# Node phase gating reworked: SiLU moved to ScalarE, the sigmoid gate expressed through tanh with halved vector weights

A Trainium2 kernel in raw Bass, reviewed for correctness before it was run.

## The reference

~~~python
import numpy as np
import jax
import jax.numpy as jnp
def _softmax(x, axis=-1):
    return jax.nn.softmax(x, axis=axis)
def _gelu(x):
    return jax.nn.gelu(x, approximate=True)
def _silu(x):
    return jax.nn.silu(x)
def _sigmoid(x):
    return jax.nn.sigmoid(x)
def _layernorm(x, axis=-1, eps=1e-05):
    m = jnp.mean(x, axis=axis, keepdims=True)
    v = jnp.var(x, axis=axis, keepdims=True)
    return (x - m) / jnp.sqrt(v + eps)
def _scatter_add(tgt, idx, src, axis=0):
    return tgt.at[idx].add(src)
def _segment_sum(src, seg, n):
    return jax.ops.segment_sum(src, seg, n)
kernel_name = 'mk_gnn_preln_d1_gnn_r64_586c95'
def setup_inputs(seed: int=0):
    np.random.seed(seed)
    _w = jnp.asarray
    def _rec_inputs():
        import jax
        import jax.numpy as jnp
        _gk = jax.random.key(seed)
        x = -0.0009044 + 1 * jax.random.normal(jax.random.fold_in(_gk, 1), (100000, 160), jnp.float32)
        src = jax.random.randint(jax.random.fold_in(_gk, 2), (25000,), 0, 100000, jnp.int32)
        dst = jnp.minimum((100000 * jax.random.uniform(jax.random.fold_in(_gk, 3), (25000,)) ** 2.0).astype(jnp.int32), 99999)
        _o = jnp.argsort(dst, stable=True)
        src = src[_o]
        dst = dst[_o]
        edge_attr_3 = 0.00047201 + 1.00023 * jax.random.normal(jax.random.fold_in(_gk, 11), (25000, 3), jnp.float32)
        edge_attr_64 = 0.000279952 + 1.00013 * jax.random.normal(jax.random.fold_in(_gk, 12), (25000, 64), jnp.float32)
        return (x, src, dst, edge_attr_3, edge_attr_64)
    x, src, dst, edge_attr_3, edge_attr_64 = _rec_inputs()
    def _L0_gnn_setup():
        import jax, jax.numpy as jnp
        import numpy as np
        N_NODES = 10000
        N_EDGES = 5000
        MUL0, MUL1 = (64, 32)
        EDGE_DIM = 64
        W_NUMEL = 224
        DENOM = 32.0
        SQRT3 = 3.0 ** 0.5
        INV_SQRT3 = 1.0 / SQRT3
        INV_SQRT2 = 2.0 ** (-0.5)
        def _forward(node_feature, edge_attr, edge_feature, W_skip0, W_skip1, W_nl0, W_nl1, W_fc1, W_fc2, W_out_s, W_out_v, edge_index):
            N = node_feature.shape[0]
            E = edge_attr.shape[0]
            s = node_feature[:, :MUL0]
            v = node_feature[:, MUL0:].reshape(N, MUL1, 3)
            skip_s = s @ W_skip0
            skip_v = jnp.einsum('nmi,mk->nki', v, W_skip1)
            s = s @ W_nl0
            v = jnp.einsum('nmi,mk->nki', v, W_nl1)
            rhat = edge_attr / jnp.linalg.norm(edge_attr, axis=-1, keepdims=True)
            sh1 = SQRT3 * rhat
            w = jax.nn.relu(edge_feature @ W_fc1) @ W_fc2
            w0, w1, w2, w3, w4 = jnp.split(w, [64, 128, 160, 192], axis=-1)
            src, dst = (edge_index[0], edge_index[1])
            xs = s[dst]
            xv = v[dst]
            out0a = w0 * xs
            out0b = w3 * (jnp.einsum('emi,ei->em', xv, sh1) * INV_SQRT3)
            out1a = (w1 * xs)[:, :, None] * sh1[:, None, :]
            out1b = w2[:, :, None] * xv
            out1c = w4[:, :, None] * (jnp.cross(xv, sh1[:, None, :]) * INV_SQRT2)
            tp = jnp.concatenate([out0a, out0b, out1a.reshape(E, -1), out1b.reshape(E, -1), out1c.reshape(E, -1)], axis=-1)
            agg = jax.ops.segment_sum(tp, src, num_segments=N) / DENOM
            agg_s = agg[:, :96]
            agg_v = agg[:, 96:].reshape(N, 128, 3)
            out_s = agg_s @ W_out_s + skip_s
            out_v = jnp.einsum('nmi,mk->nki', agg_v, W_out_v) + skip_v
            fs = jax.nn.silu(out_s[:, :MUL0])
            gate = jax.nn.sigmoid(out_s[:, MUL0:MUL0 + 32])
            gv = gate[:, :, None] * out_v
            return jnp.concatenate([fs, gv.reshape(N, -1)], axis=-1)
        key = jax.random.key(seed)
        ks = jax.random.split(key, 12)
        def lin(k, fi, fo):
            return jax.random.normal(k, (fi, fo), jnp.float32) / np.float32(np.sqrt(fi))
        return {'node_feature': jax.random.normal(ks[0], (N_NODES, MUL0 + 3 * MUL1), jnp.float32), 'edge_attr': jax.random.normal(ks[1], (N_EDGES, 3), jnp.float32), 'edge_feature': jax.random.normal(ks[2], (N_EDGES, EDGE_DIM), jnp.float32), 'W_skip0': lin(ks[3], MUL0, 96), 'W_skip1': lin(ks[4], MUL1, 32), 'W_nl0': lin(ks[5], MUL0, MUL0), 'W_nl1': lin(ks[6], MUL1, MUL1), 'W_fc1': lin(ks[7], EDGE_DIM, 64), 'W_fc2': lin(ks[8], 64, W_NUMEL), 'W_out_s': lin(ks[9], 96, 96), 'W_out_v': lin(ks[10], 128, 32), 'edge_index': jax.random.randint(ks[11], (2, N_EDGES), 0, N_NODES)}
    _L0_gnn_all = _L0_gnn_setup()
    _L0_gnn_in = {k: v for k, v in _L0_gnn_all.items() if k in ('W_skip0', 'W_skip1', 'W_nl0', 'W_nl1', 'W_fc1', 'W_fc2', 'W_out_s', 'W_out_v')}
    del _L0_gnn_all
    return {'x': x, 'src': src, 'dst': dst, 'edge_attr_3': edge_attr_3, 'edge_attr_64': edge_attr_64, 'L0_gnn_W_skip0': _L0_gnn_in['W_skip0'], 'L0_gnn_W_skip1': _L0_gnn_in['W_skip1'], 'L0_gnn_W_nl0': _L0_gnn_in['W_nl0'], 'L0_gnn_W_nl1': _L0_gnn_in['W_nl1'], 'L0_gnn_W_fc1': _L0_gnn_in['W_fc1'], 'L0_gnn_W_fc2': _L0_gnn_in['W_fc2'], 'L0_gnn_W_out_s': _L0_gnn_in['W_out_s'], 'L0_gnn_W_out_v': _L0_gnn_in['W_out_v']}
def reference(x, src, dst, edge_attr_3, edge_attr_64, L0_gnn_W_skip0, L0_gnn_W_skip1, L0_gnn_W_nl0, L0_gnn_W_nl1, L0_gnn_W_fc1, L0_gnn_W_fc2, L0_gnn_W_out_s, L0_gnn_W_out_v):
    import jax
    import jax.numpy as jnp
    def _L0_gnn_ref(node_feature, edge_attr, edge_feature, W_skip0, W_skip1, W_nl0, W_nl1, W_fc1, W_fc2, W_out_s, W_out_v, edge_index):
        import jax, jax.numpy as jnp
        import numpy as np
        N_NODES = 10000
        N_EDGES = 5000
        MUL0, MUL1 = (64, 32)
        EDGE_DIM = 64
        W_NUMEL = 224
        DENOM = 32.0
        SQRT3 = 3.0 ** 0.5
        INV_SQRT3 = 1.0 / SQRT3
        INV_SQRT2 = 2.0 ** (-0.5)
        def _forward(node_feature, edge_attr, edge_feature, W_skip0, W_skip1, W_nl0, W_nl1, W_fc1, W_fc2, W_out_s, W_out_v, edge_index):
            N = node_feature.shape[0]
            E = edge_attr.shape[0]
            s = node_feature[:, :MUL0]
            v = node_feature[:, MUL0:].reshape(N, MUL1, 3)
            skip_s = s @ W_skip0
            skip_v = jnp.einsum('nmi,mk->nki', v, W_skip1)
            s = s @ W_nl0
            v = jnp.einsum('nmi,mk->nki', v, W_nl1)
            rhat = edge_attr / jnp.linalg.norm(edge_attr, axis=-1, keepdims=True)
            sh1 = SQRT3 * rhat
            w = jax.nn.relu(edge_feature @ W_fc1) @ W_fc2
            w0, w1, w2, w3, w4 = jnp.split(w, [64, 128, 160, 192], axis=-1)
            src, dst = (edge_index[0], edge_index[1])
            xs = s[dst]
            xv = v[dst]
            out0a = w0 * xs
            out0b = w3 * (jnp.einsum('emi,ei->em', xv, sh1) * INV_SQRT3)
            out1a = (w1 * xs)[:, :, None] * sh1[:, None, :]
            out1b = w2[:, :, None] * xv
            out1c = w4[:, :, None] * (jnp.cross(xv, sh1[:, None, :]) * INV_SQRT2)
            tp = jnp.concatenate([out0a, out0b, out1a.reshape(E, -1), out1b.reshape(E, -1), out1c.reshape(E, -1)], axis=-1)
            agg = jax.ops.segment_sum(tp, src, num_segments=N) / DENOM
            agg_s = agg[:, :96]
            agg_v = agg[:, 96:].reshape(N, 128, 3)
            out_s = agg_s @ W_out_s + skip_s
            out_v = jnp.einsum('nmi,mk->nki', agg_v, W_out_v) + skip_v
            fs = jax.nn.silu(out_s[:, :MUL0])
            gate = jax.nn.sigmoid(out_s[:, MUL0:MUL0 + 32])
            gv = gate[:, :, None] * out_v
            return jnp.concatenate([fs, gv.reshape(N, -1)], axis=-1)
        return _forward(node_feature, edge_attr, edge_feature, W_skip0, W_skip1, W_nl0, W_nl1, W_fc1, W_fc2, W_out_s, W_out_v, edge_index)
    edge_index = jnp.stack([src, dst])
    h = jnp.maximum(_layernorm(x, axis=-1), 0.0)
    x = x + _L0_gnn_ref(h, edge_attr_3, edge_attr_64, L0_gnn_W_skip0, L0_gnn_W_skip1, L0_gnn_W_nl0, L0_gnn_W_nl1, L0_gnn_W_fc1, L0_gnn_W_fc2, L0_gnn_W_out_s, L0_gnn_W_out_v, edge_index)
    return x
_drawn_inputs = setup_inputs
def setup_inputs(seed=0):
    import zlib
    import numpy as np
    out = dict(_drawn_inputs(seed))
    spreads = {}
    factors = {'edge_attr_3': 8.0,
     'edge_attr_64': 8.0,
     'L0_gnn_W_nl0': 8.0,
     'L0_gnn_W_nl1': 8.0,
     'L0_gnn_W_fc1': 8.0,
     'L0_gnn_W_fc2': 8.0,
     'L0_gnn_W_out_s': 8.0,
     'L0_gnn_W_out_v': 8.0,
     'L0_gnn_W_skip0': 7.02,
     'L0_gnn_W_skip1': 28.875}
    for name, (base, spread) in spreads.items():
        noise = np.random.default_rng([zlib.crc32(name.encode()), seed]).standard_normal(out[name].shape)
        drawn = base * np.exp(spread * noise) if base else spread * noise
        out[name] = jnp.asarray(drawn.astype(out[name].dtype))
    for name, factor in factors.items():
        out[name] = (out[name] * factor).astype(out[name].dtype)
    return out
~~~

## The kernel before

This version passed the check below.

Parts that the change does not touch are left out, as marked.

~~~python
from contextlib import ExitStack
import concourse.bass as bass
from concourse import mybir
ALU = mybir.AluOpType
ACT = mybir.ActivationFunctionType
F32 = mybir.dt.float32
F16 = mybir.dt.float16
BF16 = mybir.dt.bfloat16
I32 = mybir.dt.int32
AX_X = mybir.AxisListType.X
P = 128
EPS = 1e-5
def gnn_layer(nc, x, src, dst, edge_vec, edge_feat_t, w_skip0, w_skip1, w_nl0, w_nl1,
              w_fc1, w_fc2, w_out_s, w_out_v, out):
    N, F = x.shape
    S = w_skip0.shape[0]
    V = w_skip1.shape[0]
    SG = w_skip0.shape[1]
    W = w_fc2.shape[1]
    Z = SG + 3 * V
    assert (S, V, F, SG, W) == (64, 32, 160, 96, 224)
    ET, NT = src.shape
    GE = 4
    NG = NT // GE
    EF = w_fc1.shape[0]
    assert NT % GE == 0 and NT % 8 == 0
    G = 8
    MN = P * G
    NM = -(-N // MN)
    LAST_P = (N - (NM - 1) * MN) // G
    assert N % G == 0
    BPM = G // 2
    NB = NM * BPM
    CAP = P
    MW = 200
    LOCAL, NODE = Z, Z + 1
    TP = 2 * P + 3 * V
    TS = 256
    messages = nc.dram_tensor("messages", (1 + ET * NT, MW), F32).ap()
    with ExitStack() as ctx:
        def sb(name, shape, dt=F32):
            return ctx.enter_context(nc.sbuf_tensor(name, shape, dt))
        def sem(name):
            return ctx.enter_context(nc.semaphore(name))
# ... lines 45 to 74 left out
        most_i = sb("most_i", [ET, 1], I32)
        wsk_a = sb("wsk_a", [P, SG + 2 * V])
        wsk_z = sb("wsk_z", [P, 4 * V])
        wnl_a = sb("wnl_a", [P, S + 2 * V])
        wnl_z = sb("wnl_z", [P, 4 * V])
        wfc1 = sb("wfc1", [2 * EF, 2 * EF])
        wfc2 = sb("wfc2", [2 * EF, W])
        wo_a = sb("wo_a", [P, V + SG])
        wo_b = sb("wo_b", [P, SG + 3 * V])
        wo_c = sb("wo_c", [3 * V, 3 * V])
        BR = 8
        bin_hot = sb("bin_hot", [ET, BR, NB], BF16)
# ... lines 87 to 91 left out
        D = 4
# ... lines 93 to 96 left out
        U = 4
# ... lines 98 to 103 left out
        with ExitStack() as msg_ctx:
            def sb_msg(name, shape, dt=F32):
                return msg_ctx.enter_context(nc.sbuf_tensor(name, shape, dt))
# ... lines 107 to 121 left out
            w4xv = sb_msg("w4xv", [ET, GE, 3, V])
            cr_a = sb_msg("cr_a", [ET, GE, 3, V])
            cr_b = sb_msg("cr_b", [ET, GE, 3, V])
            tpt = sb_msg("tpt", [P, 2, 3 * ET])
        RC = 10
        NC = NT // RC
        CREDIT = 2 * RC
        again = sb("again", [ET, 2, RC, MW])
        rel = sb("rel", [ET, 2, RC])
        macro_base = sb("macro_base", [ET, 1])
        iota_key = sb("iota_key", [ET, MN])
        key_hot = sb("key_hot", [ET, 2, MN])
        slot_m = sb("slot_m", [P, U, BPM], I32)
        mg = sb("mg", [P, U, BPM, MW])
        hot = sb("hot", [P, 2, BPM, 2 * P])
        off = sb("off", [P, 2 * P])
        nt_a = sb("nt_a", [P, 2, 4 * P])
        nt_z = sb("nt_z", [P, 2, P])
        sg = sb("sg", [P, 2, 4, SG])
        ob = sb("ob", [P, U, G, F])
        s_in = sem("s_in")
        s_pad = sem("s_pad")
        s_w = sem("s_w")
        s_clr = sem("s_clr")
        s_const = sem("s_const")
        s_gp_steps = sem("s_gp_steps")
        s_dve_steps = sem("s_dve_steps")
        s_tab = sem("s_tab")
        s_sqrt = sem("s_sqrt")
        s_wready = sem("s_wready")
        s_row0 = sem("s_row0")
        s_held = sem("s_held")
        b_hot = sem("b_hot")
        b_pre = sem("b_pre")
        b_rank = sem("b_rank")
        b_off = sem("b_off")
        b_slot = sem("b_slot")
# ... lines 159 to 193 left out
        class Nodes:
            def __init__(self, name):
                self.x = [sem(f"{name}_x{u}") for u in range(U)]
                self.idx = sem(f"{name}_idx")
                self.g = [sem(f"{name}_g{u}") for u in range(U)]
                self.c = sem(f"{name}_c")
                self.var = sem(f"{name}_var")
                self.pw = sem(f"{name}_pw")
                self.ln = sem(f"{name}_ln")
                self.norm = sem(f"{name}_norm")
                self.norm_d = sem(f"{name}_norm_d")
                self.t = sem(f"{name}_t")
                self.ht = sem(f"{name}_ht")
                self.hot = sem(f"{name}_hot")
                self.off = sem(f"{name}_off")
                self.hot_a = sem(f"{name}_hot_a")
                self.z = sem(f"{name}_z")
                self.sg = sem(f"{name}_sg")
                self.mul = sem(f"{name}_mul")
                self.res = sem(f"{name}_res")
                self.st = [sem(f"{name}_st{u}") for u in range(U)]
        OPEN, ROUNDS = "open", "rounds"
        main = Nodes("n")
        redo = Nodes("r")
        r_iota = sem("r_iota")
        r_key = sem("r_key")
        r_m = [sem("r_m0"), sem("r_m1")]
        r_rel = sem("r_rel")
        r_base = sem("r_base")
        r_used = sem("r_used")
        weight_loads = [(wfc2[0:EF, :], w_fc2), (wfc2[EF:2 * EF, :], w_fc2)]
        for j in range(2):
            part = slice(EF * j, EF * j + EF)
            weight_loads.append((wfc1[part, part], w_fc1))
        weight_loads += [(wo_a[0:S, V:V + SG], w_out_s[0:S, :]), (wo_a[S:2 * S, 0:V], w_out_v[0:S, :]),
                         (wo_b[3 * V:4 * V, 0:SG], w_out_s[S:S + V, :]),
                         (wsk_a[0:S, 0:SG], w_skip0), (wnl_a[0:S, 0:S], w_nl0)]
        for j in range(3):
            part = slice(V * j, V * j + V)
            weight_loads += [(wo_b[part, SG + V * j:SG + V * j + V], w_out_v[S:S + V, :]),
                             (wo_c[part, part], w_out_v[S + V:S + 2 * V, :])]
        for j in range(2):
            rows = slice(S + V * j, S + V * j + V)
            weight_loads += [(wsk_a[rows, SG + V * j:SG + V * j + V], w_skip1),
                             (wnl_a[rows, S + V * j:S + V * j + V], w_nl1)]
        for j in range(4):
            cols = slice(V * j, V * j + V)
            weight_loads += [(wsk_z[j:P:4, cols], w_skip1), (wnl_z[j:P:4, cols], w_nl1)]
        def wait(eng, s, value):
            if not (isinstance(value, int) and value <= 0):
                eng.wait_ge(s, value)
        def earlier(q, b, depth, per):
            return q // depth * per if isinstance(q, int) else (q - b) * (per // depth)
        def edge_tiles(eng, body):
# ... lines 248 to 271 left out
        def macros(eng, body):
            full = (NM - 4 - U) // U
            for i in range(U):
                body(i, i % U)
            with eng.Fori(0, full) as r:
                for u in range(U):
                    body(U * r + (U + u), u)
            for i in range(U + U * full, NM):
                body(i, i % U)
        def macro_exists(i):
            return not isinstance(i, int) or 0 <= i < NM
        with ExitStack() as psum_ctx:
            def ps(name, shape, dt=F32):
                return psum_ctx.enter_context(nc.psum_tensor(name, shape, dt))
# ... lines 286 to 303 left out
            def _(sp):
# ... lines 305 to 325 left out
                def nodes(n, every, parts=(OPEN, ROUNDS)):
# ... lines 327 to 332 left out
                    def store_o(i, u):
                        sp.wait_ge(n.res, i + 1)
                        if isinstance(i, int) and i == NM - 1:
                            rows = out[(NM - 1) * MN:N, :].rearrange("(p g) f -> p g f", g=G)
                            sp.dma_start(rows, ob[0:LAST_P, u, :, :]).then_inc(n.st[u], 16)
                        else:
                            rows = out[bass.ds(i * MN, MN), :].rearrange("(p g) f -> p g f", g=G)
                            sp.dma_start(rows, ob[:, u, :, :]).then_inc(n.st[u], 16)
                    if OPEN in parts:
                        load_x(0, 0)
# ... lines 343 to 362 left out
                    for u in range(U):
                        sp.wait_ge(n.st[u], 16 * len(range(u, NM, U)))
                nodes(main, False, (OPEN,))
                groups(sp, round_e)
# ... lines 367 to 371 left out
            def _(pool):
# ... lines 373 to 386 left out
                def rows_of(q, b):
                    wait(pool, e_x[b], earlier(q, b, D, 64))
                    pool.tensor_copy(dst_g[:, b, :], dst_i[:, bass.ds(q * GE, GE)]).then_inc(e_idx, 1)
                def gathers(q, b):
# ... lines 391 to 416 left out
                def round_e(q, b):
# ... lines 418 to 423 left out
                    if within(q - 1):
# ... lines 425 to 430 left out
                        pool.tensor_tensor(cr_a[:, :, 2, :], w4xv[:, :, 0, :],
                                           h[:, :, 1:2].to_broadcast((ET, GE, V)), ALU.mult).then_inc(e_gp, 1)
                    if isinstance(q, int) and q == NG:
                        nodes(main, False, (OPEN,))
                def nodes(n, every, parts=(OPEN, ROUNDS)):
                    def rows_of(i, u):
                        wait(pool, n.g[u], earlier(i, u, U, 64))
                        pool.tensor_copy(slot_m[:, u, :], slots_i[:, bass.ds(i * BPM, BPM)]).then_inc(n.idx, 1)
                    def fetch(i, u):
# ... lines 440 to 478 left out
            def _(dve):
# ... lines 480 to 496 left out
                link(dve.tensor_tensor(vec_d2[:], vec_sq[:, :, 0], vec_sq[:, :, 1], ALU.add))
                dve.tensor_tensor(vec_d2[:], vec_d2[:], vec_sq[:, :, 2], ALU.add).then_inc(s_tab, 1)
                dve.tensor_copy(iota_bin[:], iota_i[:, 0:NB])
                dve.tensor_copy(iota_slot[:], iota_i[:, 0:CAP])
# ... lines 501 to 509 left out
                link(dve.tensor_copy(row_no[:], row_i[:]))
                def layer_norm(rows, stat, sums, chain, base, done, meanwhile=(None, None)):
                    for t in range(rows.shape[1]):
                        last = dve.bn_stats(stat[:, t, :], rows[:, t, :])
# ... lines 514 to 516 left out
                    dve.tensor_tensor(sums[:, 1, :], stat[:, :, 2], stat[:, :, 5], ALU.add)
                    dve.tensor_tensor(sums[:, 2, :], stat[:, :, 1], stat[:, :, 4], ALU.add).then_inc(chain, 1)
                    if meanwhile[0]:
                        meanwhile[0]()
                    dve.wait_ge(chain, base + 2)
                    dve.tensor_tensor(sums[:, 3, :], sums[:, 0, :], sums[:, 0, :], ALU.mult)
                    dve.tensor_scalar(sums[:, 1, :], sums[:, 1, :], 1.0 / F, EPS, ALU.mult, ALU.add).then_inc(chain, 1)
                    if meanwhile[1]:
                        meanwhile[1]()
                    dve.wait_ge(chain, base + 3)
                    dve.scalar_tensor_tensor(out=sums[:, 4, :], in0=sums[:, 3, :], scalar=0.25,
                                             in1=sums[:, 1, :], op0=ALU.mult, op1=ALU.add).then_inc(done, 1)
                def shift(bias, sums, rstd):
                    return dve.scalar_tensor_tensor(out=bias, in0=sums[:, 2, :], scalar=-0.5, in1=rstd,
# ... lines 531 to 534 left out
                def stats_e(q, b):
                    dve.wait_ge(e_x[b], earlier(q, b, D, 64) + 64)
                    wait(dve, e_norm, q - D + 1)
                    layer_norm(xg[0:ET, b, :, :], e_stat[:, b, :, :], e_sum[:, b, :, :], e_sums, 3 * q, e_var)
                dve.memset(most[:], 0.0)
                dve.tensor_scalar(neg_tile[:], tile_no[:], -1.0, None, ALU.mult).then_inc(b_const, 1)
                def bins_of(t, k):
                    wait(dve, b_tab, t - BR + 1)
# ... lines 543 to 563 left out
                dve.scalar_tensor_tensor(out=slots_i[:], in0=p_tile, scalar=float(ET), in1=tab_row[:],
                                         op0=ALU.mult, op1=ALU.add).then_inc(b_fin, 1)
                def products(p, c):
                    w = w_sb[:, c, :, :]
                    h3 = hat[:, bass.ds(p * GE, GE), 0:3].unsqueeze(3)
                    h = hat[:, bass.ds(p * GE, GE), :]
                    dve.wait_ge(e_wsb, p + 1)
# ... lines 571 to 573 left out
                    wait(dve, e_tt, GE * (p - 1))
                    dve.tensor_tensor(w4xv[:], w[:, :, W - V:W].unsqueeze(2).to_broadcast((ET, GE, 3, V)),
                                      p_xv, ALU.mult).then_inc(e_w4xv, 1)
                    dve.tensor_tensor(xvh[:], h3.to_broadcast((ET, GE, 3, V)), p_xv, ALU.mult).then_inc(e_dot, 1)
                    dve.tensor_tensor(tp[:, c, :, 0:2 * S].rearrange("p t (j k) -> p t j k", j=2),
                                      w[:, :, 0:2 * S].rearrange("p t (j k) -> p t j k", j=2),
                                      p_xs.unsqueeze(2).to_broadcast((ET, GE, 2, S)), ALU.mult)
                    dve.tensor_tensor(tp[:, c, :, P:P + 3 * V].rearrange("p t (i k) -> p t i k", i=3),
                                      w[:, :, 2 * S:2 * S + V].unsqueeze(2).to_broadcast((ET, GE, 3, V)),
                                      p_xv, ALU.mult).then_inc(e_px, 1)
                    dve.wait_ge(e_dot, 3 * p + 1)
                    dve.tensor_tensor(dot[:, 0, :, :], xvh[:, :, 0, :], xvh[:, :, 1, :], ALU.add).then_inc(e_dot, 1)
                    dve.wait_ge(e_w4xv, p + 1)
                    dve.tensor_tensor(cr_b[:, :, 0, :], w4xv[:, :, 2, :], h[:, :, 1:2].to_broadcast((ET, GE, V)), ALU.mult)
                    dve.wait_ge(e_dot, 3 * p + 2)
                    dve.tensor_tensor(dot[:, 1, :, :], dot[:, 0, :, :], xvh[:, :, 2, :], ALU.add).then_inc(e_dot, 1)
                    dve.tensor_tensor(cr_b[:, :, 1:3, :], w4xv[:, :, 0:2, :],
                                      h[:, :, 2:4].unsqueeze(3).to_broadcast((ET, GE, 2, V)), ALU.mult).then_inc(e_cross, 1)
                    dve.wait_ge(e_dot, 3 * p + 3)
                    dve.tensor_tensor(tp[:, c, :, P + 3 * V:2 * P], dot[:, 1, :, :],
# ... lines 594 to 598 left out
                def complete(p, c):
                    h3 = hat[:, bass.ds(p * GE, GE), 0:3].unsqueeze(3).to_broadcast((ET, GE, 3, V))
                    v = msg[:, c, :, V + SG:V + Z].rearrange("p t (i k) -> p t i k", i=3)
                    dve.wait_ge(e_msb, 2 * p + 2)
                    wait(dve, e_fix, p)
                    dve.tensor_tensor(hu[:], msg[:, c, :, 0:V].unsqueeze(2).to_broadcast((ET, GE, 3, V)), h3,
                                      ALU.mult).then_inc(e_hu, 1)
                    dve.tensor_copy(msg[:, c, :, V + LOCAL:V + NODE + 1], place_of[:, bass.ds(p * GE, GE), :])
                    dve.wait_ge(e_hu, p + 1)
                    dve.tensor_tensor(v, v, hu[:], ALU.add).then_inc(e_fix, 1)
                def round_e(q, b):
                    if within(q + 1):
# ... lines 611 to 619 left out
                def nodes(n, every, parts=(OPEN, ROUNDS)):
                    def stats_n(i, u, meanwhile=(None, None)):
                        dve.wait_ge(n.x[u], earlier(i, u, U, 16) + 16)
                        wait(dve, n.norm, 2 * (i - U) + 2)
                        wait(dve, n.norm_d, 2 * (i - U) + 2)
                        layer_norm(xb[:, u, :, :], n_stat[:, u, :, :], n_sum[:, u, :, :], n.c, 3 * i, n.var,
                                   meanwhile)
                    def hot_n(i, u, bins=range(BPM - 1)):
                        if 0 in bins:
                            dve.wait_ge(n.g[u], earlier(i, u, U, 64) + 64)
                            wait(dve, n.z, 2 * (i - 2) + 2)
                        for k in bins:
                            last = dve.tensor_scalar(hot[:, u % 2, k, :], iota_local[:], mg[:, u, k, LOCAL:LOCAL + 1],
                                                     None, ALU.is_equal)
                        if BPM - 2 in bins:
                            last.then_inc(n.hot, 1)
                    def gate(i, u, h):
                        if h == 0:
                            wait(dve, n.st[u], earlier(i, u, U, 16))
                        dve.wait_ge(n.sg, 2 * i + h + 1)
                        z = q_z[h]
                        o = ob[:, u, 4 * h:4 * h + 4, :]
                        dve.tensor_tensor(o[:, :, 0:S], z[:, :, 0:S], sg[:, h, :, 0:S], ALU.mult)
                        dve.tensor_tensor(o[:, :, S:F].rearrange("p t (i k) -> p t i k", i=3),
                                          z[:, :, SG:Z].rearrange("p t (i k) -> p t i k", i=3),
                                          sg[:, h, :, S:SG].unsqueeze(2).to_broadcast((P, 4, 3, V)),
                                          ALU.mult).then_inc(n.mul, 1)
                    def residual(i, u):
                        dve.wait_ge(n.mul, 2 * i + 2)
                        dve.tensor_tensor(ob[:, u, :, :], ob[:, u, :, :], xb[:, u, :, :], ALU.add).then_inc(n.res, 1)
                    def places(i):
                        def chunk(k, b):
                            c = i * NC + k
                            dve.wait_ge(r_m[b], (c + (2 if b == 0 else 1)) // 2 * 16 if isinstance(c, int)
                                        else (c + (2 if b == 0 else 1)) * 8)
                            dve.tensor_scalar(rel[:, b, :], again[:, b, :, NODE], macro_base[:, :], None,
                                              ALU.subtract).then_inc(r_rel, 1)
                            dve.wait_ge(r_rel, c + 1)
                            for t in range(RC):
                                m = c * RC + t
                                dve.wait_ge(r_used, m - 1 + CREDIT)
                                dve.tensor_scalar(key_hot[:, t % 2, :], iota_key[:], rel[:, b, t:t + 1], None,
                                                  ALU.is_equal).then_inc(n.hot, 1)
                        chunks(dve, chunk)
                        dve.tensor_scalar(macro_base[:], macro_base[:], float(MN), None, ALU.add).then_inc(r_base, 1)
                        dve.wait_ge(r_base, i + 1)
                    def shift_n(i, u):
                        dve.wait_ge(n.pw, i + 1)
                        shift(n_bias[:, u, :], n_sum[:, u, :, :], n_rstd[:, u, :]).then_inc(n.ln, 1)
                    def norm_last(i, u):
                        wait(dve, n.t, 2 * (i - 2) + 2)
                        dve.wait_ge(n.ln, i + 1)
                        for g in (3, 7):
                            dve.tensor_scalar(nn[:, u % 2, g // 4, :, 3], xb[:, u, g, :], n_rstd[:, u, g:g + 1],
                                              n_bias[:, u, g:g + 1], ALU.mult, ALU.add).then_inc(n.norm_d, 1)
                    if OPEN in parts:
                        stats_n(0, 0)
# ... lines 677 to 683 left out
                    def round_n(i, u):
# ... lines 685 to 693 left out
                        else:
                            hots = [None, None]
                        if macro_exists(i + 2):
                            stats_n(i + 2, (u + 2) % U, hots)
# ... lines 698 to 700 left out
                                    h()
                        if every:
                            places(i)
                        gate(i, u, 0)
                    macros(dve, round_n)
                    gate(NM - 1, (NM - 1) % U, 1)
                    residual(NM - 1, (NM - 1) % U)
                dve.wait_ge(s_sqrt, 1)
                link(dve.reciprocal(vec_r[:], vec_r[:]))
                link(dve.tensor_tensor(vec_n[:, 0, :], vec_r[:], vec_d2[:], ALU.mult))
                link(dve.tensor_tensor(vec_n[:, 1, :], vec_n[:, 0, :], vec_r[:], ALU.mult))
                link(dve.tensor_scalar(vec_n[:, 0, :], vec_n[:, 1, :], -0.5, 1.5, ALU.mult, ALU.add))
                link(dve.tensor_tensor(vec_r[:], vec_r[:], vec_n[:, 0, :], ALU.mult))
                link(dve.tensor_tensor(hat[:, :, 0:3], vec[:], vec_r[:, :].unsqueeze(2).to_broadcast((ET, NT, 3)), ALU.mult))
                dve.tensor_copy(hat[:, :, 3], hat[:, :, 0]).then_inc(s_tab, 1)
                dve.wait_ge(s_tab, 2)
                dve.wait_ge(s_w, 16 * len(weight_loads))
                dve.tensor_scalar(wo_a[0:S, :], wo_a[0:S, :], 1.0 / 32.0, None, ALU.mult)
                dve.tensor_scalar(wo_a[S:2 * S, :], wo_a[S:2 * S, :], 3.0 ** 0.5 / 32.0, None, ALU.mult)
                dve.tensor_scalar(wo_b[:], wo_b[:], 1.0 / 32.0, None, ALU.mult)
                dve.tensor_scalar(wo_c[:], wo_c[:], 1.5 ** 0.5 / 32.0, None, ALU.mult).then_inc(s_wready, 1)
                groups(dve, round_e)
                nodes(main, False, (ROUNDS,))
                dve.wait_ge(b_fin, 1)
                with dve.If(dve.value_load(most_i[0:1, 0:1]) > CAP):
                    dve.wait_ge(r_iota, 1)
                    for g in range(2):
                        dve.tensor_scalar(iota_key[:, 512 * g:512 * g + 512], iota_i[0:ET, :], float(4 * g), None, ALU.add)
                    dve.memset(macro_base[:], 0.0).then_inc(r_key, 1)
                    dve.wait_ge(r_key, 1)
                    nodes(redo, True)
            @block.scalar
            def _(act):
                act.wait_ge(s_tab, 1)
                act.activation(vec_r[:], vec_d2[:], ACT.Sqrt).then_inc(s_sqrt, 1)
                def norm_e(q, b, tiles):
                    act.wait_ge(e_ln, q + 1)
                    wait(act, e_t, q - 1)
                    for t in tiles:
                        last = act.activation(hn[:, b % 2, :, t], xg[0:ET, b, t, :], ACT.Relu,
                                              bias=e_bias[:, b, t:t + 1], scale=e_rstd[:, b, t:t + 1])
                    if GE - 1 in tiles:
                        last.then_inc(e_norm, 1)
                norm_e(0, 0, range(GE))
                act.wait_ge(b_const, 1)
                def slots_of(t, k):
                    act.activation(slot_t[:, k % GE, :], off_slot[:, k % GE, :], ACT.Relu,
                                   bias=tile_no[:, bass.ds(t, 1)], scale=neg_tile[:, bass.ds(t, 1)]).then_inc(b_slot, 1)
                def tile_b(t, k):
                    wait(act, b_tab, t - GE + 1)
                    wait(act, b_off, t)
                    act.wait_ge(b_rank, t + 1)
                    act.activation(off_slot[:, k % GE, :], iota_slot[0:ET, :], ACT.Abs, bias=rank[:, k:k + 1],
                                   scale=-1.0).then_inc(b_off, 1)
                    if tile_exists(t - 1):
                        slots_of(t - 1, (k - 1) % BR)
# ... lines 757 to 761 left out
                def round_e(q, b):
# ... lines 763 to 769 left out
                    def put(p, c, j):
                        if within(p):
                            act.wait_ge(e_m, GE * p + 2 * j + 2)
                            if j == 0:
                                wait(act, e_st[c], earlier(p, c, 2, 16))
                            act.activation(msg[:, c, 2 * j:2 * j + 2, 0:V + Z], p_m, ACT.Copy).then_inc(e_msb, 1)
                    if within(q):
# ... lines 777 to 800 left out
                def nodes(n, every, parts=(OPEN, ROUNDS)):
                    def norm(i, u, h):
                        act.wait_ge(n.ln, i + 1)
                        wait(act, n.t, 2 * (i - 2) + h + 1)
                        for g in range(4 * h, 4 * h + 3):
                            last = act.activation(nn[:, u % 2, h, :, g % 4], xb[:, u, g, :], ACT.Relu,
                                                  bias=n_bias[:, u, g:g + 1], scale=n_rstd[:, u, g:g + 1])
                        last.then_inc(n.norm, 1)
                    def evacuate(i, h):
                        act.wait_ge(n.t, 2 * i + h + 1)
                        wait(act, n.z, 2 * i + h - 1)
                        act.activation(nt_a[:, h, :], q_t[h], ACT.Relu)
                        act.activation(nt_z[:, h, :], q_tz[h], ACT.Relu).then_inc(n.ht, 1)
                    def distances(i, u):
                        act.wait_ge(n.g[u], earlier(i, u, U, 64) + 64)
                        wait(act, n.hot_a, i)
                        act.activation(off[:], iota_local[:], ACT.Abs, bias=mg[:, u, BPM - 1, LOCAL:LOCAL + 1],
                                       scale=-1.0).then_inc(n.off, 1)
                    def last_hot(i, u):
                        wait(act, n.z, 2 * (i - 2) + 2)
                        act.wait_ge(n.off, i + 1)
                        act.activation(hot[:, u % 2, BPM - 1, :], off[:], ACT.Relu, bias=ones[:, 0:1],
                                       scale=-1.0).then_inc(n.hot_a, 1)
                    def sigmoids(i, h):
                        act.wait_ge(n.z, 2 * i + h + 1)
                        wait(act, n.mul, 2 * i + h - 1)
                        act.activation(sg[:, h, :, :], q_z[h][:, :, 0:SG], ACT.Sigmoid).then_inc(n.sg, 1)
                    if OPEN in parts:
                        norm(0, 0, 0)
                        norm(0, 0, 1)
                    if ROUNDS not in parts:
                        return
                    evacuate(0, 0)
                    if not every:
                        distances(0, 0)
                        last_hot(0, 0)
                    def round_n(i, u):
                        if macro_exists(i - 1):
                            sigmoids(i - 1, 1)
                        evacuate(i, 1)
                        if macro_exists(i + 1):
                            norm(i + 1, (u + 1) % U, 0)
                            if not every:
                                distances(i + 1, (u + 1) % U)
                        sigmoids(i, 0)
                        if macro_exists(i + 1):
                            if not every:
                                last_hot(i + 1, (u + 1) % U)
                            evacuate(i + 1, 0)
                            norm(i + 1, (u + 1) % U, 1)
                    macros(act, round_n)
                    sigmoids(NM - 1, 1)
                groups(act, round_e)
                nodes(main, False, (ROUNDS,))
                act.wait_ge(b_fin, 1)
                with act.If(act.value_load(most_i[0:1, 0:1]) > CAP):
                    nodes(redo, True)
            @block.tensor
            def _(pe):
                pe.wait_ge(b_hot, 1)
                for o in (p_cnt[0], p_cnt[1], p_tile, p_row):
                    pe.matmul(o, zeros_bf[0:ET, 0:o.shape[0]], zeros_bf[0:ET, :], start=True, stop=False,
                              skip_group_check=True)
                def count(k, tri, of):
                    return pe.matmul(p_cnt[k % 2], tri[:], bin_hot[:, of % BR, :], start=False, stop=False,
                                     skip_group_check=True)
                def table(t, k):
                    pe.wait_ge(b_slot, t + 1)
                    pe.wait_ge(b_row, t + 1)
                    for o, slot in ((p_tile, slot_t), (p_row, slot_r)):
# ... lines 871 to 905 left out
                def round_e(q, b):
# ... lines 907 to 916 left out
                    def project(t):
# ... lines 918 to 920 left out
                        if isinstance(p, int) and p + t == 0:
                            pe.wait_ge(s_wready, 1)
                        if t % 2 == 0:
                            wait(pe, e_msb, 2 * p + t // 2)
                        a = tpt[:, t % 2, :]
                        pe.matmul(p_m[:, t % 2, 0:V + SG], a[:, 0:ET], wo_a[:], start=(t % 2 == 0), stop=True,
                                  skip_group_check=True)
                        pe.matmul(p_m[:, t % 2, V:V + Z], a[:, ET:2 * ET], wo_b[:], start=False, stop=True,
                                  skip_group_check=True)
                        last = pe.matmul(p_m[:, t % 2, V + SG:V + Z], a[0:3 * V, 2 * ET:3 * ET], wo_c[:],
                                         start=False, stop=True, skip_group_check=True)
                        last.then_inc(e_m, 1)
# ... lines 933 to 944 left out
                    if within(q):
                        pe.wait_ge(e_f[c], earlier(q, c, 2, 16) + 16)
                        pe.wait_ge(e_ht, q + 1)
                        pe.matmul(p_h, wfc1[:], ef[:, c, :], start=True, stop=True).then_inc(e_h1, 1)
# ... lines 949 to 967 left out
                                last = pe.matmul(p_x[:, 2 * j:2 * j + 2, P:F], hz[:, c, :],
                                                 wnl_z[:, 2 * V * j:2 * V * j + 2 * V],
                                                 start=False, stop=True, skip_group_check=True)
                        last.then_inc(e_xs, 1)
                groups(pe, round_e)
                pe.wait_ge(e_msb, 2 * NG)
                def nodes(n, every):
                    def turn(i, u, h):
                        pe.wait_ge(n.norm, 2 * i + h + 1)
                        pe.wait_ge(n.norm_d, 2 * i + h + 1)
                        wait(pe, n.ht, 2 * i + h - 1)
                        for t in range(4):
                            pe.transpose(q_t[h][:, t * P:(t + 1) * P], nn[:, u % 2, h, 0:P, t], ident[:])
                        pe.transpose(q_tz[h], nn[:, u % 2, h, P:F, :], ident[:]).then_inc(n.t, 1)
                    def skip(i, h):
                        z = q_z[h]
                        pe.wait_ge(n.ht, 2 * i + h + 1)
                        wait(pe, n.mul, 2 * i + h - 1)
                        for t in range(4):
                            pe.matmul(z[:, t, 0:F], nt_a[:, h, t * P:(t + 1) * P], wsk_a[:], start=(t % 2 == 0),
                                      stop=False, skip_group_check=True)
                            if t % 2 == 1:
                                j = t // 2
                                pe.matmul(z[:, 2 * j:2 * j + 2, F:Z], nt_z[:, h, :],
                                          wsk_z[:, 2 * V * j:2 * V * j + 2 * V],
                                          start=False, stop=every, skip_group_check=True)
                    def add(i, u, h):
                        if h == 0:
                            pe.wait_ge(n.hot, i + 1)
                        else:
                            pe.wait_ge(n.hot_a, i + 1)
                        for t in range(4):
                            g = 4 * h + t
                            last = pe.matmul(q_z[h][:, t, 0:Z], hot[:, u % 2, g // 2, (g % 2) * P:(g % 2) * P + P],
                                             mg[:, u, g // 2, 0:Z], start=False, stop=True, skip_group_check=True)
                        last.then_inc(n.z, 1)
                    def add_every(i):
                        def chunk(k, b):
                            for t in range(RC):
                                pe.wait_ge(n.hot, (i * NC + k) * RC + t + 1)
                                for g in range(G):
                                    last = pe.matmul(q_z[g // 4][:, g % 4, 0:Z], key_hot[:, t % 2, g * P:g * P + P],
                                                     again[:, b, t, 0:Z], start=False, stop=True, skip_group_check=True)
                                last.then_inc(r_used, 1)
                        chunks(pe, chunk)
                        for h in range(2):
                            pe.matmul(q_z[h][:, 0, 0:Z], zeros_w[:], again[:, 0, 0, 0:Z], start=False, stop=True,
                                      skip_group_check=True).then_inc(n.z, 1)
                    turn(0, 0, 0)
                    def round_n(i, u):
                        turn(i, u, 1)
                        skip(i, 0)
                        if not every:
                            add(i, u, 0)
                        if macro_exists(i + 1):
                            turn(i + 1, (u + 1) % U, 0)
# ... lines 1024 to 1026 left out
                        else:
                            add(i, u, 1)
                    macros(pe, round_n)
                nodes(main, False)
# ... lines 1031 to 1034 left out
_WEIGHTS = ["W_skip0", "W_skip1", "W_nl0", "W_nl1", "W_fc1", "W_fc2", "W_out_s", "W_out_v"]
# ... lines 1036 to 1055 left out
def kernel(**inputs):
# ... lines 1057 to 1061 left out
    args = [nc.dram_tensor(n, a.shape, _mybir.dt.from_np(a.dtype), kind="ExternalInput").ap()
            for n, a in arrays.items()]
    out = nc.dram_tensor("out_0_dram", arrays["x"].shape, _mybir.dt.float32, kind="ExternalOutput").ap()
# ... lines 1065 to 1068 left out
~~~

## The change

The change takes the SiLU product off VectorE. ScalarE now writes `Silu` of the scalar columns straight into `ob`, and the gate becomes `1 + tanh(x/2)`, with the missing factor of one half folded into the weights of the vector outputs. VectorE is left with a small add and the vector product, and it can begin the add as soon as the tanh is done. New semaphores `fs` and `one` order the ScalarE output and the in-place add.

~~~diff
--- before.py
+++ after.py
@@ -136,9 +136,9 @@
         hot = sb("hot", [P, 2, BPM, 2 * P])
         off = sb("off", [P, 2 * P])
         nt_a = sb("nt_a", [P, 2, 4 * P])
         nt_z = sb("nt_z", [P, 2, P])
-        sg = sb("sg", [P, 2, 4, SG])
+        sg = sb("sg", [P, 2, 4, V])
         ob = sb("ob", [P, U, G, F])
         s_in = sem("s_in")
         s_pad = sem("s_pad")
         s_w = sem("s_w")
@@ -208,8 +208,10 @@
                 self.off = sem(f"{name}_off")
                 self.hot_a = sem(f"{name}_hot_a")
                 self.z = sem(f"{name}_z")
                 self.sg = sem(f"{name}_sg")
+                self.fs = sem(f"{name}_fs")
+                self.one = sem(f"{name}_one")
                 self.mul = sem(f"{name}_mul")
                 self.res = sem(f"{name}_res")
                 self.st = [sem(f"{name}_st{u}") for u in range(U)]
         OPEN, ROUNDS = "open", "rounds"
@@ -638,15 +640,17 @@
                             wait(dve, n.st[u], earlier(i, u, U, 16))
                         dve.wait_ge(n.sg, 2 * i + h + 1)
                         z = q_z[h]
                         o = ob[:, u, 4 * h:4 * h + 4, :]
-                        dve.tensor_tensor(o[:, :, 0:S], z[:, :, 0:S], sg[:, h, :, 0:S], ALU.mult)
+                        dve.tensor_scalar(sg[:, h, :, :], sg[:, h, :, :], 1.0, None, ALU.add).then_inc(n.one, 1)
+                        dve.wait_ge(n.one, 2 * i + h + 1)
                         dve.tensor_tensor(o[:, :, S:F].rearrange("p t (i k) -> p t i k", i=3),
                                           z[:, :, SG:Z].rearrange("p t (i k) -> p t i k", i=3),
-                                          sg[:, h, :, S:SG].unsqueeze(2).to_broadcast((P, 4, 3, V)),
+                                          sg[:, h, :, :].unsqueeze(2).to_broadcast((P, 4, 3, V)),
                                           ALU.mult).then_inc(n.mul, 1)
                     def residual(i, u):
                         dve.wait_ge(n.mul, 2 * i + 2)
+                        dve.wait_ge(n.fs, 2 * i + 2)
                         dve.tensor_tensor(ob[:, u, :, :], ob[:, u, :, :], xb[:, u, :, :], ALU.add).then_inc(n.res, 1)
                     def places(i):
                         def chunk(k, b):
                             c = i * NC + k
@@ -715,11 +719,14 @@
                 dve.tensor_copy(hat[:, :, 3], hat[:, :, 0]).then_inc(s_tab, 1)
                 dve.wait_ge(s_tab, 2)
                 dve.wait_ge(s_w, 16 * len(weight_loads))
                 dve.tensor_scalar(wo_a[0:S, :], wo_a[0:S, :], 1.0 / 32.0, None, ALU.mult)
-                dve.tensor_scalar(wo_a[S:2 * S, :], wo_a[S:2 * S, :], 3.0 ** 0.5 / 32.0, None, ALU.mult)
-                dve.tensor_scalar(wo_b[:], wo_b[:], 1.0 / 32.0, None, ALU.mult)
-                dve.tensor_scalar(wo_c[:], wo_c[:], 1.5 ** 0.5 / 32.0, None, ALU.mult).then_inc(s_wready, 1)
+                dve.tensor_scalar(wo_a[S:2 * S, :], wo_a[S:2 * S, :], 3.0 ** 0.5 / 64.0, None, ALU.mult)
+                dve.tensor_scalar(wo_b[:, 0:SG], wo_b[:, 0:SG], 1.0 / 32.0, None, ALU.mult)
+                dve.tensor_scalar(wo_b[:, SG:Z], wo_b[:, SG:Z], 1.0 / 64.0, None, ALU.mult)
+                dve.tensor_scalar(wsk_a[:, SG:F], wsk_a[:, SG:F], 0.5, None, ALU.mult)
+                dve.tensor_scalar(wsk_z[:], wsk_z[:], 0.5, None, ALU.mult)
+                dve.tensor_scalar(wo_c[:], wo_c[:], 1.5 ** 0.5 / 64.0, None, ALU.mult).then_inc(s_wready, 1)
                 groups(dve, round_e)
                 nodes(main, False, (ROUNDS,))
                 dve.wait_ge(b_fin, 1)
                 with dve.If(dve.value_load(most_i[0:1, 0:1]) > CAP):
@@ -820,12 +827,15 @@
                         wait(act, n.z, 2 * (i - 2) + 2)
                         act.wait_ge(n.off, i + 1)
                         act.activation(hot[:, u % 2, BPM - 1, :], off[:], ACT.Relu, bias=ones[:, 0:1],
                                        scale=-1.0).then_inc(n.hot_a, 1)
-                    def sigmoids(i, h):
+                    def gates(i, u, h):
+                        if h == 0:
+                            wait(act, n.st[u], earlier(i, u, U, 16))
                         act.wait_ge(n.z, 2 * i + h + 1)
                         wait(act, n.mul, 2 * i + h - 1)
-                        act.activation(sg[:, h, :, :], q_z[h][:, :, 0:SG], ACT.Sigmoid).then_inc(n.sg, 1)
+                        act.activation(sg[:, h, :, :], q_z[h][:, :, S:SG], ACT.Tanh, scale=0.5).then_inc(n.sg, 1)
+                        act.activation(ob[:, u, 4 * h:4 * h + 4, 0:S], q_z[h][:, :, 0:S], ACT.Silu).then_inc(n.fs, 1)
                     if OPEN in parts:
                         norm(0, 0, 0)
                         norm(0, 0, 1)
                     if ROUNDS not in parts:
@@ -835,22 +845,22 @@
                         distances(0, 0)
                         last_hot(0, 0)
                     def round_n(i, u):
                         if macro_exists(i - 1):
-                            sigmoids(i - 1, 1)
+                            gates(i - 1, (u + 3) % U, 1)
                         evacuate(i, 1)
                         if macro_exists(i + 1):
                             norm(i + 1, (u + 1) % U, 0)
                             if not every:
                                 distances(i + 1, (u + 1) % U)
-                        sigmoids(i, 0)
+                        gates(i, u, 0)
                         if macro_exists(i + 1):
                             if not every:
                                 last_hot(i + 1, (u + 1) % U)
                             evacuate(i + 1, 0)
                             norm(i + 1, (u + 1) % U, 1)
                     macros(act, round_n)
-                    sigmoids(NM - 1, 1)
+                    gates(NM - 1, (NM - 1) % U, 1)
                 groups(act, round_e)
                 nodes(main, False, (ROUNDS,))
                 act.wait_ge(b_fin, 1)
                 with act.If(act.value_load(most_i[0:1, 0:1]) > CAP):
@@ -982,8 +992,9 @@
                     def skip(i, h):
                         z = q_z[h]
                         pe.wait_ge(n.ht, 2 * i + h + 1)
                         wait(pe, n.mul, 2 * i + h - 1)
+                        wait(pe, n.fs, 2 * i + h - 1)
                         for t in range(4):
                             pe.matmul(z[:, t, 0:F], nt_a[:, h, t * P:(t + 1) * P], wsk_a[:], start=(t % 2 == 0),
                                       stop=False, skip_group_check=True)
                             if t % 2 == 1:
~~~

## The check

The check is the build for the chip, then a run in the instruction-level simulator with its race detector on. The run must end, and the outputs must be finite and agree with the reference within bounds. The ways it can end:

A. it passes
B. a data race: two accesses to the same memory (SBUF, PSUM or DRAM) that nothing orders, a PSUM bank conflict among them
C. a semaphore race: a wait that different increments can meet, or an increment or clear that is not ordered with a wait and can change what the wait sees
D. deadlock or hang: instructions wait on each other for ever, whether the build finds the cycle, the simulator stops, or the run times out
E. NaN or inf turns up in an output or on the way
F. wrong values: finite, but they differ from the reference by more than the check allows
G. a read of memory that was never written or still holds another tile's data, or an access out of bounds
H. the build refuses the kernel: no space, an operand or instruction that the hardware rules do not allow, or a check of the builder such as low-precision accumulation
I. the chip stops the program with an error

## The review, before the run

**Least trusted: PSUM `q_z[h]` between ScalarE and VectorE.**
- Before, ScalarE made one read of `q_z[h]` (`ACT.Sigmoid`, then `n.sg`). VectorE read the banks only after `dve.wait_ge(n.sg, 2 * i + h + 1)`, so the two engines never shared a bank in time.
- Now the `ACT.Tanh` read carries `n.sg`, and a second read, `q_z[h][:, :, 0:S]` through `ACT.Silu`, follows and carries `n.fs`.
- VectorE's `gate` waits for `n.sg` and its own `n.one`, then reads `z[:, :, SG:Z]`. It does not wait for `n.fs`. Only `residual` and PE's `skip` do.
- The `Silu` read and the gate product's read are therefore unordered. `start=(t % 2 == 0)` indicates two tiles per bank. Both reads take all four tiles on all 128 partitions, so they cover the same two banks in every quadrant.
- The columns are disjoint, but the Trainium skill's page "PSUM — Partial Sum Buffer" says that two engines on one bank and quadrant collide even when both only read, at disjoint columns too.
- By the VectorE page's cycle table, `Silu` over 256 elements takes about (172+256)/1.2 = 357 ns. The add over 128 SBUF elements takes about 130 to 190 ns. The PSUM product can start while `Silu` is still streaming, on every macro and both halves.
- Swapping the two activations, or waiting for `n.fs` in `gate`, would close this. The open question is whether the detector counts two reads of one bank as a conflict.

**Counts.** `fs` and `one` each rise once per (i, h), in order.
- `gate` waits for `one` at 2i+h+1, which is exact.
- `residual` waits for `fs` at 2i+2, so both `Silu` halves have landed.
- `skip(i, h)` waits for `fs` at 2i+h-1, which is the count after (i-1, h), the previous user of that half.
- The totals reach 2·98 = 196.

**`ob`.** ScalarE writes columns 0:64 and VectorE writes 64:160, which are disjoint. ScalarE waits for `n.st[u]` at `earlier(i, u, U, 16)` when h is 0, and program order covers h of 1. `(u + 3) % U` is the right slot for i-1. `residual` waits for both writers, and the store waits for `n.res`.

**`sg`.** The next tanh into a half waits for `n.mul` at 2i+h-1, after the product that read it. The in-place add is separated from its reader by `n.one`.

**SBUF reuse after `msg_ctx`.** `sg` shrinks by 2048 bytes, so `ob` moves down. The first writes to `sg` and `ob` follow `n.z`. That depends on `n.hot` and on gathered messages, hence on the finished edge phase.

**Deadlock.** ScalarE's new wait needs the store of macro i-4, whose `fs` increments came rounds earlier. `skip` needs `fs` from macro i-1, whose `n.z` PE has already posted. No cycle was found.

**Redo pass.** `skip(0, h)` has no `fs` wait, but `turn` waits for `n.norm`, which ScalarE issues after its last `Silu`. About 64 edges fall in each of 392 bins, so the branch is unlikely to run.

**Weights.**
- `wo_a[S:2 * S]` holds only vector weights and is halved, which also halves the `hu` term.
- `wo_b` is split exactly at SG, and `wo_c` is halved.
- `wsk_a[:, SG:F]` and `wsk_z` hold all the vector skip weights.
- All scaling follows the `s_w` wait and precedes `s_wready`, which PE meets before any `skip`.

**Numerics.** (1 + tanh(x/2))·v/2 equals sigmoid(x)·v. The rounding of `1 + tanh` near -1 is about 1e-7 of the vector value. Saturated `Silu` inputs stay finite.

**Shapes and operands.** Tanh is [P,4,32] on both sides and Silu is [P,4,64]. The gate product has one PSUM input. Scale as an immediate is already used in the file, and four more semaphores look affordable.

Chances: A 0.34, B 0.56, C 0.01, D 0.02, E 0.01, F 0.02, G 0.01, H 0.02, I 0.01.

Forecast: B

## The result

The version failed with a data race.

~~~text
PsumBankConflict: PSUM bank conflict (core 0): DVE READ(bank2) and the earlier Activation READ(bank2) both use PSUM bank 4, partitions 0-31, and nothing orders them: the earlier instruction is Activation instruction #1120 and engine DVE is only synchronized with Activation instructions through #1119. Two engines may not access one 2048-byte PSUM bank within the same 32-partition quadrant at the same time, reads included and whether or not their bytes overlap (here partitions 0-127 on Activation and 0-127 on DVE): the bank is one single-ported RAM per partition and the hardware does not arbitrate. On trn2 the NEFF runs to completion and NRT reports TRAINIUM_NC_ERROR_TYPE_PSUM_COLLISION (NRT_EXEC_COMPLETED_WITH_ERR, code 1004), a colliding read can return corrupted data and a colliding Activation or DVE write is mostly dropped; measured for every pairing of a PE write, an Activation read or write and a DVE read or write in one block, clean across quadrants and across banks. Order the two with a semaphore wait, or put them on different banks. (neuron-cc's scheduler fences such pairs, in a pass concourse does not run; Tile serializes the accesses to each PSUM bank.)
Prior Instruction I-6800 : ACT Activation out=[dt.float32@ob_set:[[5120, 128], [160, 4], [1, 64]]] in=[dt.float32@bank2_set:[[1024, 128], [256, 4], [1, 64]], 0, 1, 0] func=ActivationFunctionType.Silu  update:S[n_fs]++1
Current Instruction I-3210 : DVE TensorTensor wait:S[n_one]>=1 out=[dt.float32@ob_set+64:[[5120, 128], [160, 4], [1, 96]]] in=[dt.float32@bank2_set+96:[[1024, 128], [256, 4], [1, 96]], dt.float32@sg_set:[[256, 128], [32, 4], [0, 3], [1, 32]]] op=AluOpType.mult  update:S[n_mul]++1
~~~

## The repair

A later version passed the same check. Against the failing version:

~~~diff
--- before.py
+++ after.py
@@ -636,26 +636,26 @@
                         if BPM - 2 in bins:
                             last.then_inc(n.hot, 1)
                     def gate(i, u, h):
                         if h == 0:
                             wait(dve, n.st[u], earlier(i, u, U, 16))
                         dve.wait_ge(n.sg, 2 * i + h + 1)
                         z = q_z[h]
                         o = ob[:, u, 4 * h:4 * h + 4, :]
                         dve.tensor_scalar(sg[:, h, :, :], sg[:, h, :, :], 1.0, None, ALU.add).then_inc(n.one, 1)
+                        dve.wait_ge(n.fs, 2 * i + h + 1)
                         dve.wait_ge(n.one, 2 * i + h + 1)
                         dve.tensor_tensor(o[:, :, S:F].rearrange("p t (i k) -> p t i k", i=3),
                                           z[:, :, SG:Z].rearrange("p t (i k) -> p t i k", i=3),
                                           sg[:, h, :, :].unsqueeze(2).to_broadcast((P, 4, 3, V)),
                                           ALU.mult).then_inc(n.mul, 1)
                     def residual(i, u):
                         dve.wait_ge(n.mul, 2 * i + 2)
-                        dve.wait_ge(n.fs, 2 * i + 2)
                         dve.tensor_tensor(ob[:, u, :, :], ob[:, u, :, :], xb[:, u, :, :], ALU.add).then_inc(n.res, 1)
                     def places(i):
                         def chunk(k, b):
                             c = i * NC + k
                             dve.wait_ge(r_m[b], (c + (2 if b == 0 else 1)) // 2 * 16 if isinstance(c, int)
                                         else (c + (2 if b == 0 else 1)) * 8)
                             dve.tensor_scalar(rel[:, b, :], again[:, b, :, NODE], macro_base[:, :], None,
                                               ALU.subtract).then_inc(r_rel, 1)
                             dve.wait_ge(r_rel, c + 1)
@@ -987,19 +987,18 @@
                         pe.wait_ge(n.norm_d, 2 * i + h + 1)
                         wait(pe, n.ht, 2 * i + h - 1)
                         for t in range(4):
                             pe.transpose(q_t[h][:, t * P:(t + 1) * P], nn[:, u % 2, h, 0:P, t], ident[:])
                         pe.transpose(q_tz[h], nn[:, u % 2, h, P:F, :], ident[:]).then_inc(n.t, 1)
                     def skip(i, h):
                         z = q_z[h]
                         pe.wait_ge(n.ht, 2 * i + h + 1)
                         wait(pe, n.mul, 2 * i + h - 1)
-                        wait(pe, n.fs, 2 * i + h - 1)
                         for t in range(4):
                             pe.matmul(z[:, t, 0:F], nt_a[:, h, t * P:(t + 1) * P], wsk_a[:], start=(t % 2 == 0),
                                       stop=False, skip_group_check=True)
                             if t % 2 == 1:
                                 j = t // 2
                                 pe.matmul(z[:, 2 * j:2 * j + 2, F:Z], nt_z[:, h, :],
                                           wsk_z[:, 2 * V * j:2 * V * j + 2 * V],
                                           start=False, stop=every, skip_group_check=True)
                     def add(i, u, h):
~~~

## Which parts matter

Each of these was run through the same check:

- only the part of the repair at lines 645 to 645 (from `dve.wait_ge(n.one, 2 * i + h + 1)`) of the failing version: passed the check
- only the part of the repair at lines 652 to 652 (from `dve.wait_ge(n.fs, 2 * i + 2)`) of the failing version: failed with a data race, as before
- only the part of the repair at lines 996 to 996 (from `wait(pe, n.fs, 2 * i + h - 1)`) of the failing version: failed with a data race, as before

## Why

**The fault.** The change gives ScalarE two reads of the PSUM tensor `q_z[h]`, and VectorE's read of it waits only for the first. In `gates`, the `ACT.Tanh` read of `q_z[h][:, :, S:SG]` carries `n.sg`. The `ACT.Silu` read of `q_z[h][:, :, 0:S]` follows it and carries `n.fs`.

In `gate`, VectorE waits for `n.sg`, adds one to `sg` in SBUF and waits for its own `n.one`. It then runs the product that reads `z[:, :, SG:Z]`. Neither wait says anything about the Silu. The `n.fs` waits stand in `residual`, after the product, and in PE's `skip`.

Before the change, one `ACT.Sigmoid` read carried `n.sg`, and VectorE read `z` only after it. Splitting that read in two left the old semaphore covering the first of the two reads and not the second.

**The message.** The VectorE instruction waits for `S[n_one]>=1`. In `dve.wait_ge(n.one, 2 * i + h + 1)` the value 1 means i = 0 and h = 0, so this is the first gate of the main pass. It reads `bank2_set+96`, which is `SG`, and the ScalarE instruction is the Silu over `bank2_set` from column 0. VectorE is "only synchronized with Activation instructions through #1119", while the Silu is #1120. By code order #1119 is the Tanh.

The columns are disjoint, 0 to 63 against 96 to 191. Both patterns, however, step 256 fp32 values over four tiles on 128 partitions. Two tiles fill one 2048-byte bank, so both instructions touch the same two banks in every quadrant. The tool forbids that for reads as well. The same lines serve every macro and both halves, but the message shows only this first pair.

**The repair.** The added `dve.wait_ge(n.fs, 2 * i + h + 1)` before the product removes the fault. `n.fs` rises once per (i, h) in that order, so the value is met only when the Silu of this macro and half has completed. Applied alone at line 645, it passed the check. It is a cure, because the two accesses are now truly ordered. It also sits after the `sg` add, so that add may still overlap the Silu; it touches no PSUM.

**The other two parts.** Removing the wait from `residual`, or the one from `skip`, with no other change to the failing version, failed with a data race as before. They are clean-up that the new wait makes possible:
- `residual` waits for `n.mul` at 2i+2, and each product behind that count has already waited for its Silu.
- `skip(i, h)` waits for `n.mul` at 2i+h-1, which is the count after the product of (i-1, h). That product waited for `n.fs` at the same value.

The full repair passed with both removed.

Another order would be to issue the Silu first and let the Tanh behind it carry `n.sg`. `evacuate` already relies on the second of two activations in this way. This was not run, and it would delay the start of the `sg` add.

**Not settled.** The message shows a missing order. It does not show whether the two reads overlapped in simulated time, or on how many macros they would have.

## On a chip

It would do harm if the two reads overlap in time: the page "PSUM — Partial Sum Buffer" of the Trainium skill reports that a ScalarE read with a VectorE read on one bank and quadrant, even at disjoint columns, ends with status 1004 and mostly wrong data in the colliding readers. The tool message names the same status and says that a colliding read can return corrupted data. That they would overlap here rests only on the estimate in the review (Silu about 357 ns against an add of about 130 to 190 ns), not on a run.

## The review in hindsight

The review chose the right letter and the right pair of instructions. The deciding step was to ask which ScalarE read each semaphore covers: "It does not wait for `n.fs`. Only `residual` and PE's `skip` do." It then worked out that the two patterns share banks in every quadrant although the columns are disjoint, so disjoint columns did not close the suspicion. One of its two proposed cures, waiting for `n.fs` in `gate`, is the line that passed alone.

The one thing it left open was "whether the detector counts two reads of one bank as a conflict", which kept 0.34 on a pass. The skill page it cited settles that for the chip, and the message confirms it for the check. The counts it gave for `n.fs` in `residual` and `skip` were right, and those waits had no part in the fault.

## What to carry to other kernels

When one PSUM read on an engine is split into two, find every consumer of the old semaphore and ask which of the two reads it now covers. Compare accesses from different engines by bank and 32-partition quadrant, not by column: two engines' reads of disjoint columns in one bank and quadrant still need an order. A wait for the second read that stands after the other engine's access, as `residual` had it, does not protect that access. Once the right wait precedes the access, later waits on the same semaphore may become redundant, as two did here.
